# Near-key product of one token tile moved from VectorE to GpSimd in the attention section

A Trainium2 kernel in raw Bass, reviewed for correctness before it was run.

## The reference

~~~python
import numpy as np
import jax
import jax.numpy as jnp
def _softmax(x, axis=-1):
    return jax.nn.softmax(x, axis=axis)
def _gelu(x):
    return jax.nn.gelu(x, approximate=True)
def _silu(x):
    return jax.nn.silu(x)
def _sigmoid(x):
    return jax.nn.sigmoid(x)
def _layernorm(x, axis=-1, eps=1e-05):
    m = jnp.mean(x, axis=axis, keepdims=True)
    v = jnp.var(x, axis=axis, keepdims=True)
    return (x - m) / jnp.sqrt(v + eps)
def _scatter_add(tgt, idx, src, axis=0):
    return tgt.at[idx].add(src)
def _segment_sum(src, seg, n):
    return jax.ops.segment_sum(src, seg, n)
kernel_name = 'mk_vit_tower_d1_tok_img768_r4_afa6cb'
def setup_inputs(seed: int=0):
    np.random.seed(seed)
    _w = jnp.asarray
    def _rec_inputs():
        import jax
        import jax.numpy as jnp
        _rk = jax.random.key(seed)
        x = -0.000348323 + 0.999952 * jax.random.normal(jax.random.fold_in(_rk, 1), (8, 3, 128, 128), jnp.float32)
        return x
    x = _rec_inputs()
    def _L0_tok_setup():
        import jax, jax.numpy as jnp
        import numpy as np
        PATCH = 16
        DIM = 192
        LN_EPS = 1e-05
        def _spt_forward(x, ln_gamma, ln_beta, w, b):
            B, C, H, W = x.shape
            p = PATCH
            x_right = jnp.pad(x, ((0, 0), (0, 0), (0, 0), (1, 0)))[:, :, :, :-1]
            x_left = jnp.pad(x, ((0, 0), (0, 0), (0, 0), (0, 1)))[:, :, :, 1:]
            x_down = jnp.pad(x, ((0, 0), (0, 0), (1, 0), (0, 0)))[:, :, :-1, :]
            x_up = jnp.pad(x, ((0, 0), (0, 0), (0, 1), (0, 0)))[:, :, 1:, :]
            xc = jnp.concatenate((x, x_right, x_left, x_down, x_up), axis=1)
            C5 = 5 * C
            h, wgrid = (H // p, W // p)
            tokens = xc.reshape(B, C5, h, p, wgrid, p)
            tokens = tokens.transpose(0, 2, 4, 3, 5, 1)
            tokens = tokens.reshape(B, h * wgrid, p * p * C5)
            mean = jnp.mean(tokens, axis=-1, keepdims=True)
            var = jnp.var(tokens, axis=-1, keepdims=True)
            normed = (tokens - mean) * jax.lax.rsqrt(var + LN_EPS) * ln_gamma + ln_beta
            return jnp.einsum('bnd,de->bne', normed, w) + b
        key = jax.random.key(seed)
        k1, k2 = jax.random.split(key)
        B, C, H, W = (32, 3, 96, 96)
        patch_dim = PATCH * PATCH * 5 * C
        x = jax.random.normal(k1, (B, C, H, W), dtype=jnp.float32)
        ln_gamma = jnp.ones((patch_dim,), dtype=jnp.float32)
        ln_beta = jnp.zeros((patch_dim,), dtype=jnp.float32)
        w = jax.random.normal(k2, (patch_dim, DIM), dtype=jnp.float32) * patch_dim ** (-0.5)
        b = jnp.zeros((DIM,), dtype=jnp.float32)
        return {'x': x, 'ln_gamma': ln_gamma, 'ln_beta': ln_beta, 'w': w, 'b': b}
    _L0_tok_all = _L0_tok_setup()
    _L0_tok_in = {k: v for k, v in _L0_tok_all.items() if k in ('ln_gamma', 'ln_beta', 'w', 'b')}
    del _L0_tok_all
    def _L0_attn_setup():
        import jax, jax.numpy as jnp
        import numpy as np
        B, S, D = (2, 512, 192)
        H, STRIDE = (12, 8)
        HD = D // H
        def _stride_mask(S, stride, causal):
            i = jnp.arange(S)[:, None]
            j = jnp.arange(S)[None, :]
            strided = j % stride == 0
            if causal:
                strided = strided & (j <= i)
            return strided | (j == i) | (j == i - 1)
        key = jax.random.key(seed)
        k0, k1, k2 = jax.random.split(key, 3)
        x = jax.random.normal(k0, (B, S, D), dtype=jnp.float32)
        qkv_w = jax.random.normal(k1, (3 * D, D), dtype=jnp.float32) * 0.02
        qkv_b = jnp.zeros((3 * D,), dtype=jnp.float32)
        out_w = jax.random.normal(k2, (D, D), dtype=jnp.float32) * 0.02
        out_b = jnp.zeros((D,), dtype=jnp.float32)
        return {'x': x, 'qkv_w': qkv_w, 'qkv_b': qkv_b, 'out_w': out_w, 'out_b': out_b}
    _L0_attn_all = _L0_attn_setup()
    _L0_attn_in = {k: v for k, v in _L0_attn_all.items() if k in ('qkv_w', 'qkv_b', 'out_w', 'out_b')}
    del _L0_attn_all
    def _L0_ffn_setup():
        import jax, jax.numpy as jnp
        import numpy as np
        E, C, F, K = (8, 192, 768, 2)
        key = jax.random.key(seed)
        k0, k1, k2, k3 = jax.random.split(key, 4)
        B, T = (8, 512)
        return {'x': jax.random.normal(k0, (B, T, C), jnp.float32), 'router_w': jax.random.normal(k1, (E, C), jnp.float32) * 0.02, 'w1': jax.random.normal(k2, (E, C, F), jnp.float32) * 0.02, 'b1': jnp.zeros((E, F), jnp.float32), 'w2': jax.random.normal(k3, (E, F, C), jnp.float32) * 0.02, 'b2': jnp.zeros((E, C), jnp.float32)}
    _L0_ffn_all = _L0_ffn_setup()
    _L0_ffn_in = {k: v for k, v in _L0_ffn_all.items() if k in ('router_w', 'w1', 'b1', 'w2', 'b2')}
    del _L0_ffn_all
    return {'x': x, 'L0_tok_ln_gamma': _L0_tok_in['ln_gamma'], 'L0_tok_ln_beta': _L0_tok_in['ln_beta'], 'L0_tok_w': _L0_tok_in['w'], 'L0_tok_b': _L0_tok_in['b'], 'L0_attn_qkv_w': _L0_attn_in['qkv_w'], 'L0_attn_qkv_b': _L0_attn_in['qkv_b'], 'L0_attn_out_w': _L0_attn_in['out_w'], 'L0_attn_out_b': _L0_attn_in['out_b'], 'L0_ffn_router_w': _L0_ffn_in['router_w'], 'L0_ffn_w1': _L0_ffn_in['w1'], 'L0_ffn_b1': _L0_ffn_in['b1'], 'L0_ffn_w2': _L0_ffn_in['w2'], 'L0_ffn_b2': _L0_ffn_in['b2']}
def reference(x, L0_tok_ln_gamma, L0_tok_ln_beta, L0_tok_w, L0_tok_b, L0_attn_qkv_w, L0_attn_qkv_b, L0_attn_out_w, L0_attn_out_b, L0_ffn_router_w, L0_ffn_w1, L0_ffn_b1, L0_ffn_w2, L0_ffn_b2):
    import jax
    import jax.numpy as jnp
    def _L0_tok_ref(x, ln_gamma, ln_beta, w, b):
        import jax, jax.numpy as jnp
        import numpy as np
        PATCH = 16
        DIM = 192
        LN_EPS = 1e-05
        def _spt_forward(x, ln_gamma, ln_beta, w, b):
            B, C, H, W = x.shape
            p = PATCH
            x_right = jnp.pad(x, ((0, 0), (0, 0), (0, 0), (1, 0)))[:, :, :, :-1]
            x_left = jnp.pad(x, ((0, 0), (0, 0), (0, 0), (0, 1)))[:, :, :, 1:]
            x_down = jnp.pad(x, ((0, 0), (0, 0), (1, 0), (0, 0)))[:, :, :-1, :]
            x_up = jnp.pad(x, ((0, 0), (0, 0), (0, 1), (0, 0)))[:, :, 1:, :]
            xc = jnp.concatenate((x, x_right, x_left, x_down, x_up), axis=1)
            C5 = 5 * C
            h, wgrid = (H // p, W // p)
            tokens = xc.reshape(B, C5, h, p, wgrid, p)
            tokens = tokens.transpose(0, 2, 4, 3, 5, 1)
            tokens = tokens.reshape(B, h * wgrid, p * p * C5)
            mean = jnp.mean(tokens, axis=-1, keepdims=True)
            var = jnp.var(tokens, axis=-1, keepdims=True)
            normed = (tokens - mean) * jax.lax.rsqrt(var + LN_EPS) * ln_gamma + ln_beta
            return jnp.einsum('bnd,de->bne', normed, w) + b
        return _spt_forward(x, ln_gamma, ln_beta, w, b)
    def _L0_attn_ref(x, qkv_w, qkv_b, out_w, out_b):
        import jax, jax.numpy as jnp
        import numpy as np
        B, S, D = (2, 512, 192)
        H, STRIDE = (12, 8)
        HD = D // H
        def _stride_mask(S, stride, causal):
            i = jnp.arange(S)[:, None]
            j = jnp.arange(S)[None, :]
            strided = j % stride == 0
            if causal:
                strided = strided & (j <= i)
            return strided | (j == i) | (j == i - 1)
        Bx, Sx, Dx = x.shape
        qkv = x @ qkv_w.T + qkv_b
        qkv = qkv.reshape(Bx, Sx, 3, H, HD)
        q, k, v = jnp.transpose(qkv, (2, 0, 3, 1, 4))
        scale = HD ** (-0.5)
        attn = jnp.einsum('bhid,bhjd->bhij', q, k) * scale
        mask = _stride_mask(Sx, STRIDE, True)
        attn = jnp.where(mask[None, None], attn, -jnp.inf)
        a = jax.nn.softmax(attn, axis=-1)
        a = jnp.nan_to_num(a, nan=0.0)
        out = jnp.einsum('bhij,bhjd->bhid', a, v)
        out = jnp.transpose(out, (0, 2, 1, 3)).reshape(Bx, Sx, Dx)
        return out @ out_w.T + out_b
    def _L0_ffn_ref(x, router_w, w1, b1, w2, b2):
        import jax, jax.numpy as jnp
        import numpy as np
        E, C, F, K = (8, 192, 768, 2)
        B, T, Cc = x.shape
        flat = x.reshape(-1, Cc)
        logits = flat @ router_w.T
        probs = jax.nn.softmax(logits.astype(jnp.float32), axis=-1)
        top_w, top_i = jax.lax.top_k(probs, K)
        top_w = (top_w / top_w.sum(-1, keepdims=True)).astype(x.dtype)
        out = jnp.zeros_like(flat)
        for e in range(E):
            w_e = jnp.sum(top_w * (top_i == e), axis=-1)[:, None]
            h = jax.nn.gelu(flat @ w1[e] + b1[e], approximate=False)
            out = out + w_e * (h @ w2[e] + b2[e])
        return out.reshape(B, T, Cc)
    h = _L0_tok_ref(x, L0_tok_ln_gamma, L0_tok_ln_beta, L0_tok_w, L0_tok_b)
    h = h + _L0_attn_ref(_layernorm(h, axis=-1), L0_attn_qkv_w, L0_attn_qkv_b, L0_attn_out_w, L0_attn_out_b)
    h = h + _L0_ffn_ref(_layernorm(h, axis=-1), L0_ffn_router_w, L0_ffn_w1, L0_ffn_b1, L0_ffn_w2, L0_ffn_b2)
    return h
_drawn_inputs = setup_inputs
def setup_inputs(seed=0):
    import zlib
    import numpy as np
    out = dict(_drawn_inputs(seed))
    spreads = {'L0_tok_ln_gamma': (1.0, 0.2),
     'L0_tok_ln_beta': (0.0, 0.1),
     'L0_tok_b': (0.0, 0.1),
     'L0_attn_qkv_b': (0.0, 0.288),
     'L0_attn_out_b': (0.0, 0.1),
     'L0_ffn_b1': (0.0, 0.39),
     'L0_ffn_b2': (0.0, 0.1)}
    factors = {}
    for name, (base, spread) in spreads.items():
        noise = np.random.default_rng([zlib.crc32(name.encode()), seed]).standard_normal(out[name].shape)
        drawn = base * np.exp(spread * noise) if base else spread * noise
        out[name] = jnp.asarray(drawn.astype(out[name].dtype))
    for name, factor in factors.items():
        out[name] = (out[name] * factor).astype(out[name].dtype)
    return out
~~~

## The kernel before

This version passed the check below.

Parts that the change does not touch are left out, as marked.

~~~python
from contextlib import ExitStack
import concourse.bass as bass
from concourse import mybir
F32 = mybir.dt.float32
F32R = mybir.dt.float32r
U32 = mybir.dt.uint32
ALU = mybir.AluOpType
ACT = mybir.ActivationFunctionType
AX_X = mybir.AxisListType.X
P = 128
PATCH = 16
LN_EPS = 1e-5
HEADS = 12
STRIDE = 8
NEG = -1e30
def vit_tower(nc, x, tok_gamma, tok_beta, tok_w, tok_b, qkv_w, qkv_b, out_w, out_b,
              router_w, w1, b1, w2, b2, out):
    B, C, IMG, _ = x.shape
    D = tok_w.shape[1]
    E, _, F = w1.shape
    GRID = IMG // PATCH
    S = GRID * GRID
    T = B * S
    TT = T // P
    HD = D // HEADS
    NK = S // STRIDE
    SHIFTS = 5
    FEAT = SHIFTS * C * PATCH * PATCH
    QR = PATCH // 2
    REM = D - P
    FC = F // P
    SPAN = 3 * D + D + E
    OUT0, ROUT0 = 3 * D, 4 * D
    WROWS = 96
    HALO = 112
    NX = 8
    LMH = 2 * D + 2
    HIGH0 = D + 2
    STAGE = 2 * F + FC * D
    assert (D, HD, S, T, E, F) == (192, 16, 64, 512, 8, 768)
    with ExitStack() as ctx:
        def sb(name, shape, dt=F32):
            return ctx.enter_context(nc.sbuf_tensor(name, shape, dt))
        def sem(name):
            return ctx.enter_context(nc.semaphore(name))
        ps = ctx.enter_context(nc.psum_tensor("ps", [P, 8, 512], F32))
# ... lines 47 to 123 left out
        nt = sb("nt", [P, 4, T], F32R)
        qkv = shifted[:, 0:TT * 5 * D].rearrange("p (t n) -> p t n", t=TT)
        kv = qkv[:, :, D:].rearrange("p t (s n) -> p t s n", s=2)
        vbd = shifted[:, TT * 5 * D:TT * 5 * D + B * D].rearrange("p (b n) -> p b n", b=B)
        G, TG = 2, 2 * P
        prod = halo[:, 0:4 * D].rearrange("p (r s n) -> p r s n", r=2, s=2)
        part_sum = [a.rearrange("p (r t n) -> p r t n", r=2, t=2) for a in (halo[:, 4 * D:8 * D], raw[:, 8 * D:12 * D])]
        ptsb = halo[0:WROWS, 3 * T:4 * T]
# ... lines 132 to 135 left out
        NS = NK + 2
# ... lines 137 to 148 left out
        NG = 4
# ... lines 150 to 181 left out
        s_vps, s_vbd = sem("s_vps"), sem("s_vbd")
        s_tok, s_vtok, s_qk = sem("s_tok"), sem("s_vtok"), sem("s_qk")
        s_prod, s_near, s_sps, s_sc, s_mx, s_sub, s_exp = (
            sem(n) for n in ("s_prod", "s_near", "s_sps", "s_sc", "s_mx", "s_sub", "s_exp"))
        s_rden, s_ptps, s_pt, s_pv, s_pvn, s_o = (
            sem(n) for n in ("s_rden", "s_ptps", "s_pt", "s_pv", "s_pvn", "s_o"))
        s_ao = sem("s_ao")
        s_at, s_ahi, s_alo, s_op, s_h2 = (sem(n) for n in ("s_at", "s_ahi", "s_alo", "s_op", "s_h2"))
        s_n2t, s_n2hi, s_n2lo = sem("s_n2t"), sem("s_n2hi"), sem("s_n2lo")
        s_rt, s_gmax, s_gsub, s_gexp, s_gtop, s_gidx, s_goh, s_gden, s_gate = (
            sem(n) for n in ("s_rt", "s_gmax", "s_gsub", "s_gexp", "s_gtop", "s_gidx", "s_goh", "s_gden", "s_gate"))
        s_gtps, s_gt, s_b2, s_acc0 = sem("s_gtps"), sem("s_gt"), sem("s_b2"), sem("s_acc0")
        s_mm1, s_gelu, s_ghi, s_glo, s_mm2 = (sem(n) for n in ("s_mm1", "s_gelu", "s_ghi", "s_glo", "s_mm2"))
        s_w1hi, s_w2hi, s_w1lo, s_w2lo = (sem(n) for n in ("s_w1hi", "s_w2hi", "s_w1lo", "s_w2lo"))
        s_acc = sem("s_acc")
        s_rl, s_rlsb = sem("s_rl"), sem("s_rlsb")
        s_b2add = sem("s_b2add")
        s_kst, s_ktsb, s_den, s_nv = sem("s_kst"), sem("s_ktsb"), sem("s_den"), sem("s_nv")
        s_ndup, s_vbias, s_row, s_aodup = sem("s_ndup"), sem("s_vbias"), sem("s_row"), sem("s_aodup")
        s_wbeta, s_meansq = sem("s_wbeta"), sem("s_meansq")
        s_nvp = sem("s_nvp")
        c_euler = sem("c_euler")
        s_first, d_prev = sem("s_first"), [sem(f"d_prev{t}") for t in range(TT)]
        s_evl, s_w1m, s_dve = sem("s_evl"), sem("s_w1m"), sem("s_dve")
        block = ctx.enter_context(nc.Block())
        XB = [1, 2, 3, 4, 5, 6]
        HB = [1, 2, 3, 4]
        WB = [5, 6, 5, 6]
        EMB0, SQB, UB, BETAB = 1, 7, 0, 7
        BETA0 = 300
        SQ0 = 256
        NTB, QB, KB, VB, SB = (5, 6), 7, 6, (6, 1, 2, 3), (4, 7)
        PTB, PVB, ATB, OB, N2B = (6, 2), (0, 1), (3, 4), (5, 6), (7, 4)
        RB = 5
        EARLY = 2
        LAG = 3
        HPB = [0, 1, 2, 3]
        GTB = HPB[(2 * FC - LAG - 1) % 4]
        AB = [4, 5, 6, 7]
        WGROUPS = [(0, 0, 4, 0), (1, 0, 4, 0), (0, 4, 4, 384), (1, 4, 4, 384)]
        XGROUPS = 2 * C
        def gather_halo(eng, k):
            px = img.rearrange("p c q (w x) -> p w c q x", x=PATCH)
            g = nc.vector
            q_edge = QR - 1 if k == 0 else 0
            g.tensor_copy(halo_g[:, k, 1:GRID, 0:3 * QR].rearrange("p w (c q) -> p w c q", c=C),
                          px[:, 0:GRID - 1, :, :, PATCH - 1]).then_inc(s_gather, 1)
            g.tensor_copy(halo_g[:, k, 0:GRID - 1, 3 * QR:6 * QR].rearrange("p w (c q) -> p w c q", c=C),
                          px[:, 1:GRID, :, :, 0]).then_inc(s_gather, 1)
            g.tensor_copy(halo_g[:, k, :, 64:HALO].rearrange("p w (c x) -> p w c x", c=C),
                          px[:, :, :, q_edge, :]).then_inc(s_gather, 1)
        GATHERS = 3
        def retile(copy_op, c):
            copy_op(tiles[c], img[:, c].rearrange("p q (w x) -> p w q x", x=PATCH)).then_inc(s_tile[c], 1)
        def split_low(pool, e, slot):
            st, ws = staged[slot], wsplit[slot]
            pool.wait_ge(s_w1hi, e * 2 + 1)
            nc.gpsimd.tensor_tensor(ws[:, W1L:W1L + F], st[:, 0:F], ws[:, W1H:W1H + F].bitcast(F32),
                                    ALU.subtract).then_inc(s_w1m, 1)
            pool.wait_ge(s_w1m, e + 1)
            pool.wait_ge(s_w1hi, e * 2 + 2)
            nc.gpsimd.tensor_tensor(ws[REM:P, W1R:W1R + F], st[REM:P, F:2 * F],
                                    ws[REM:P, W1R:W1R + F].bitcast(F32), ALU.subtract).then_inc(s_w1lo, 1)
            pool.wait_ge(s_w1lo, e + 1)
            pool.wait_ge(s_w2hi, e * 2 + 2)
            w2v = ws[:, W2S:].rearrange("p (c n) -> p c n", c=FC)
            nc.gpsimd.tensor_tensor(w2v[:, :, 0:D], st[:, 2 * F:].rearrange("p (c n) -> p c n", c=FC),
                                    w2v[:, :, D:].bitcast(F32), ALU.subtract).then_inc(s_w2lo, 1)
        def copy(o, a):
            return nc.scalar.activation(o, a, ACT.Copy)
        def split_high(slot, part):
            st, ws = staged[slot], wsplit[slot]
            if part < 2:
                to = (W1H, W1R)[part]
                copy(ws[:, to:to + F], st[:, part * F:(part + 1) * F]).then_inc(s_w1hi, 1)
            else:
                c = slice((part - 2) * FC // 2, (part - 1) * FC // 2)
                copy(ws[:, W2S:].rearrange("p (c n) -> p c n", c=FC)[:, c, D:],
                     st[:, 2 * F:].rearrange("p (c n) -> p c n", c=FC)[:, c]).then_inc(s_w2hi, 1)
        def small_dmas(sp):
            def every(ap):
                return ap.unsqueeze(0).broadcast_to([P, ap.shape[0]])
            sp.dma_start(wraw[:, 0:6, 0:D], qkv_w.rearrange("(n p) d -> p n d", p=WROWS)).then_inc(d_small, 16)
            sp.dma_start(wraw[:, 6:8, 0:D], out_w.rearrange("(n p) d -> p n d", p=WROWS)).then_inc(d_small, 16)
            sp.dma_start(wraw[0:E, 8, 0:D], router_w).then_inc(d_small, 16)
            sp.dma_start(b1raw[:], b1.rearrange("e (c p) -> (e c) p", p=P)).then_inc(d_small, 16)
            sp.dma_start(tokb_row[:], every(tok_b)).then_inc(d_rows, 16)
            sp.dma_start(qkvb_row[:], every(qkv_b)).then_inc(d_rows, 16)
            sp.dma_start(outb_row[:], every(out_b)).then_inc(d_rows, 16)
            for n, (o, m) in enumerate(((0, P), (P, REM), (D, P), (D + P, REM))):
                sp.dma_start(bqk[0:m, n:n + 1], qkv_b[o:o + m].unsqueeze(1),
                             allow_slow_non_contiguous=True).then_inc(d_bqk, 16)
            for rows, n, o in ((slice(0, P), 0, 2 * D), (slice(0, REM), 1, 2 * D + P), (slice(REM, P), 1, 2 * D + P)):
                sp.dma_start(bv[rows, n:n + 1], qkv_b[o:o + rows.stop - rows.start].unsqueeze(1),
                             allow_slow_non_contiguous=True).then_inc(d_bqk, 16)
            sp.dma_start(b2sb[:], b2).then_inc(d_bqk, 16)
        SMALL_DMAS, BQK_DMAS = 4, 8
        def triple(dst, x_of, w_of, x_stationary):
            order = ((0, 0), (0, 1), (1, 0), (2, 2), (3, 2)) if x_stationary else \
                ((0, 0), (1, 0), (0, 1), (2, 2), (3, 2))
            for n, (a, b) in enumerate(order):
                lhs, rhs = (x_of(a), w_of(b)) if x_stationary else (w_of(b), x_of(a))
                mm = nc.tensor.matmul(dst, lhs, rhs, start=(n == 0), stop=(n == 4))
            return mm
        HALO_W_DMAS = 3 * C
# ... lines 287 to 295 left out
        STAGE_DMAS = 4
        @block.sync
        def _(sp):
# ... lines 299 to 302 left out
            OFF = [0, 1, -1, PATCH, -PATCH]
# ... lines 304 to 324 left out
            for t in range(TT):
                sp.wait_ge(s_qk, t + 1)
                sp.wait_ge(s_vtok, t + 1)
                if t == 0:
                    sp.wait_ge(s_first, 1)
                sp.dma_start(kv[1:P, t, 1], kv[0:P - 1, t, 0]).then_inc(d_prev[t], 16)
                if t > 0:
                    sp.dma_start(kv[0:1, t, 1], kv[P - 1:P, t - 1, 0]).then_inc(d_prev[t], 16)
            with sp.Fori(1, E // 2) as i:
                for slot in range(2):
# ... lines 335 to 343 left out
        def _(pool):
            nc.gpsimd.memset(gb_nat[:, :, 2, :], 1.0).then_inc(c_ones, 1)
            step = [0]
            def then(ins):
                step[0] += 1
                ins.then_inc(c_pool, 1)
                pool.wait_ge(c_pool, step[0])
            then(nc.gpsimd.memset(band[:], 0.0))
            then(nc.gpsimd.affine_select(out=band[:], in_=band[:], compare_op=ALU.not_equal, fill=1.0,
                                         base=BAND0, pattern=[[-1, 432]], channel_multiplier=1))
            nc.gpsimd.tensor_copy(from_right[:], band[:, BAND0 + 1:BAND0 + 1 + P]).then_inc(c_band, 1)
            then(nc.gpsimd.tensor_copy(from_left[:], band[:, BAND0 - 1:BAND0 - 1 + P]))
            pool.wait_ge(c_band, 1)
            nc.gpsimd.memset(from_right[:, :].rearrange("p (q x) -> p q x", x=PATCH)[:, :, PATCH - 1:PATCH],
                             0.0).then_inc(c_shiftm, 1)
# ... lines 359 to 361 left out
            for pick, base, per in ((pick_left, PICK0 * PATCH, PATCH),
                                    (pick_right, PICK0 * PATCH - (PATCH - 1), PATCH),
                                    (pick_last, PICK0 - (P - PATCH), 1)):
                nc.gpsimd.affine_select(out=pick, in_=pick, compare_op=ALU.not_equal, fill=1.0, base=base,
                                        pattern=[[-per, PICKW]], channel_multiplier=1).then_inc(c_pick, 1)
            pool.wait_ge(c_pick, 3)
            nc.gpsimd.memset(pick_last[:, 0:PICK0], 0.0).then_inc(c_pick, 1)
            nc.gpsimd.memset(halo_g, 0.0).then_inc(c_gath0, 1)
# ... lines 370 to 396 left out
            then(nc.gpsimd.tensor_tensor(tri_p[:], tri[:],
                                         group8[:, :].unsqueeze(1).broadcast_to([P, NK, 8]), ALU.mult))
            then(nc.gpsimd.memset(near[:], 0.0))
            then(nc.gpsimd.affine_select(out=near[:], in_=near[:], compare_op=ALU.not_equal, fill=NEG,
                                         base=0, pattern=[[-1, 2], [-8, 16]], channel_multiplier=1))
            then(nc.gpsimd.affine_select(out=near[:, 1], in_=near[:, 1], compare_op=ALU.not_equal, fill=NEG,
                                         base=0, pattern=[[-S, 16]], channel_multiplier=1))
            for e in range(E):
                nc.gpsimd.memset(iota_e[:, e:e + 1], float(e)).then_inc(c_mask, 1)
            for c in range(1, C):
                pool.wait_ge(s_xsq, 2 * c + 2)
                for half in range(2):
                    if c > 1:
                        pool.wait_ge(s_sqsum, 2 * (c - 2) + half + 1)
                    nc.gpsimd.tensor_tensor(sq[:, 0, half], sq[:, 0, half], sq[:, c, half],
                                            ALU.add).then_inc(s_sqsum, 1)
            pool.wait_ge(s_hsq, 1)
            nc.gpsimd.tensor_tensor(sq_halo[0:HALO, 0], sq_halo[0:HALO, 0], sq_halo[0:HALO, 1],
                                    ALU.add).then_inc(s_sqsum, 1)
            split_low(pool, 0, 0)
            pool.wait_ge(s_wbeta, 4 * SHIFTS)
            pool.wait_ge(s_merge, 2 * C * SHIFTS)
            nc.gpsimd.memset(kv[0:1, 0, 1], 0.0).then_inc(s_first, 1)
            def rstd(which, g):
                pool.wait_ge(s_ve, which * G + g + 1)
                nc.gpsimd.tensor_tensor(rs[:, which, 2 * g:2 * g + 2], ve[:, which, 2 * g:2 * g + 2],
                                        neg_half[:, 0:2], ALU.pow).then_inc(s_rs, 1)
            pool.wait_ge(c_ones, 3)
            for g in range(G):
                ts = slice(2 * g, 2 * g + 2)
                pool.wait_ge(s_stat, g + 1)
                nc.gpsimd.tensor_tensor(st4[:, 5, ts], st4[:, 4, ts], neg_half[:, ts], ALU.pow).then_inc(s_pow, 1)
                if g == 0:
                    rstd(0, 0)
            rstd(0, 1)
            pool.wait_ge(s_row, 1)
            pool.wait_ge(s_h, TT)
            pool.wait_ge(s_watps, 4)
            nc.gpsimd.tensor_tensor(hb[:], h[:], const_row[:, :].unsqueeze(1).broadcast_to([P, TT, D]),
                                    ALU.add).then_inc(s_hb, 1)
            def near_values(g):
                ts = slice(2 * g, 2 * g + 2)
                pool.wait_ge(s_exp, g + 1)
                for s in range(2):
                    nc.gpsimd.tensor_tensor(part_sum[g][:, s].rearrange("p t (g d) -> p t g d", d=HD),
                                            kv[:, ts, s, D:].rearrange("p t (g d) -> p t g d", d=HD),
                                            pr[:, ts, NK + s].unsqueeze(3).broadcast_to([P, 2, HEADS, HD]),
                                            ALU.mult).then_inc(s_nvp, 1)
                pool.wait_ge(s_nvp, 2 * g + 2)
                nc.gpsimd.tensor_tensor(part_sum[g][:, 0], part_sum[g][:, 0], part_sum[g][:, 1],
                                        ALU.add).then_inc(s_nv, 1)
            pool.wait_ge(s_vtok, TT)
            near_values(0)
            near_values(1)
            rstd(1, 0)
            rstd(1, 1)
            pool.wait_ge(c_euler, 1)
            pool.wait_ge(s_gsub, 1)
            nc.gpsimd.tensor_tensor(gs[:, 1], euler[:], gs[:, 0], ALU.pow).then_inc(s_gexp, 1)
            split_low(pool, 1, 1)
            with pool.Fori(1, E // 2) as i:
                for slot in range(2):
                    split_low(pool, i * 2 + slot, slot)
        @block.scalar
        def _(act):
            gv = tok_gamma.rearrange("(h p k) -> p h k", h=2, k=SHIFTS * C)
            bv = tok_beta.rearrange("(h p k) -> p h k", h=2, k=SHIFTS * C)
            act.dma_start(gb_nat[:, :, 0, :], gv).then_inc(d_gb, 16)
            act.dma_start(gb_nat[:, :, 1, :], bv).then_inc(d_gb, 16)
            act.wait_ge(d_img, 16 * B)
            retile(copy, 1)
            for g in range(XGROUPS):
                c, wh = g // 2, g % 2
                act.wait_ge(s_xt, g + 1)
                src = ps[:, XB[g], :].rearrange("p (w r k) -> p k r w", w=4, k=2)
                for out_t, s_done in ((xh, s_xhi), (sq, s_xsq))[c == C - 1:]:
                    if out_t is xh:
                        dst = xh[:, c:2 * C:C, :]
                    else:
                        dst = sq[:, c]
                    dst = dst.rearrange("p k (r w) -> p k r w", w=GRID)[:, :, :, 4 * wh:4 * wh + 4]
                    nc.scalar.activation(dst, src, ACT.Copy if out_t is xh else ACT.Square).then_inc(s_done, 1)
            for k in range(2):
                for wh in range(2):
                    act.wait_ge(s_ht, 2 * k + wh + 1)
                    src = ps[:, HB[2 * k + wh], :].rearrange("p (w b y h) -> p h b y w", w=4, b=B, h=2)
                    dst = x_halo[:, k].rearrange("p (b y w) -> p b y w", b=B, y=GRID)[:, :, :, 4 * wh:4 * wh + 4]
                    copy(dst[0:64], src[0:64, k]).then_inc(s_hcopy, 1)
                    to, of = ((1, 0), (0, 1))[k]
                    rows = GRID - 1
                    copy(dst[64:HALO, :, to:to + rows], src[64:HALO, 1 - k, :, of:of + rows]).then_inc(s_hcopy, 1)
            act.wait_ge(s_hcopy, 8)
            act.wait_ge(s_hedge, 2)
            copy(xh[0:HALO, 2 * C:NX], x_halo[0:HALO]).then_inc(s_hhi, 1)
            nc.scalar.activation(sq_halo[0:HALO], x_halo[0:HALO], ACT.Square).then_inc(s_hsq, 1)
            act.wait_ge(d_small, 16 * SMALL_DMAS)
            copy(wraw[:, 0:8, D:], wraw[:, 0:8, P:D]).then_inc(s_wdup, 1)
            copy(wraw[0:E, 8, D:], wraw[0:E, 8, P:D]).then_inc(s_wdup, 1)
            for half in range(2):
# ... lines 496 to 499 left out
            for n, (rem, _, _, col) in enumerate(WGROUPS):
                act.wait_ge(s_watps, n + 1)
                width = 384 if col == 0 else SPAN - 384
                copy(wat[:, 2 if rem else 0, col:col + width], ps[:, WB[n], 0:width]).then_inc(s_wathi, 1)
                if n == 1:
                    act.wait_ge(d_stage[0], 16 * STAGE_DMAS)
# ... lines 506 to 522 left out
            def token_major(t):
                act.wait_ge(s_tok, t + 1)
                copy(kv[:, t, 0, D:], ps[:, 3 * (t % 2) + 2, 0:D]).then_inc(s_vtok, 1)
            def exponentials(g):
                act.wait_ge(s_sub, g + 1)
# ... lines 528 to 582 left out
        def _(pe):
# ... lines 584 to 633 left out
            def rows(ch):
                return slice(0, P if ch < 2 * C else HALO)
            def embed(ch, t):
                tok = slice(t * P, (t + 1) * P)
# ... lines 638 to 645 left out
            for s in range(SHIFTS):
                pe.wait_ge(d_wsh[0][s], 16)
                for c in range(C - 1):
                    nc.tensor.matmul(ps[:, BETAB, 0:D], gb[:, 0, s, C + c:C + c + 1].broadcast_to([P, P]),
                                     wsh[:, s, 0, c * D:(c + 1) * D], start=(s + c == 0), stop=False)
            pe.wait_ge(s_hcopy, 8)
# ... lines 652 to 660 left out
            for k in range(2):
                nc.tensor.matmul(ps[:, BETAB, 0:D], gb_halo[0:HALO, k, 1:2].broadcast_to([HALO, P]),
                                 w_halo[0:HALO, k], start=False, stop=(k == 1))
            def small_transposes(groups):
# ... lines 665 to 680 left out
            for t in range(TT):
                tok = slice(t * P, (t + 1) * P)
                for n in range(3):
                    lhs = sq[:, 0, n, tok] if n < 2 else sq_halo[0:HALO, 0, tok]
                    rhs = mcol[:, n, :] if n < 2 else ones_f[0:HALO, 0:2]
                    mm = nc.tensor.matmul(ps[:, SQB, SQ0 + 2 * t:SQ0 + 2 * t + 2], lhs, rhs,
                                          start=(n == 0), stop=(n == 2))
# ... lines 688 to 722 left out
            for n, (col, part) in enumerate(((0, 0), (0, 1), (1, 2))):
                mm = nc.tensor.matmul(ps[:, UB, 0:D], bv[:, col:col + 1].broadcast_to([P, P]),
                                      wat[:, part, OUT0:OUT0 + D].bitcast(F32), start=(n == 0), stop=(n == 2))
            mm.then_inc(s_vbias, 1)
# ... lines 727 to 734 left out
            def token_major(t):
                b0 = 3 * (t % 2)
                if t >= 2:
                    pe.wait_ge(s_qk, t - 1)
                    pe.wait_ge(s_vtok, t - 1)
                own = slice(t * P, (t + 1) * P)
# ... lines 741 to 787 left out
            repeated_v(2)
            pe.wait_ge(s_qk, TT)
            pe.wait_ge(s_vtok, TT)
            repeated_v(3)
# ... lines 792 to 864 left out
            def steps(i, last):
                for j in range(2 * FC):
                    if j % FC == FC - 1:
                        layer2(i, j)
                    if j + LAG < 2 * FC:
                        layer1(i, j + LAG)
                    elif not last:
                        layer1(i + 1, j + LAG - 2 * FC)
                    if j % FC < FC - 1:
# ... lines 874 to 886 left out
        def _(dve):
# ... lines 888 to 904 left out
            nc.vector.tensor_copy(wlmh[:, 0:2 * C, D:D + 2].rearrange("p (h c) k -> p h c k", h=2),
                                  mcol[:, :, :].unsqueeze(2).broadcast_to([P, 2, C, 2])).then_inc(s_m, 1)
            dve.wait_ge(c_ones, 3)
            nc.vector.tensor_copy(wlmh[0:HALO, 2 * C:NX, D:D + 2],
# ... lines 909 to 931 left out
            for half in range(2):
                for s in range(SHIFTS):
                    dve.wait_ge(d_wsh[half][s], 16)
                    for c in range(C):
# ... lines 936 to 938 left out
                        if s == 0:
                            ins = nc.vector.tensor_scalar(dst, src, gam, None, ALU.mult)
                        else:
                            dve.wait_ge(s_merge, half * C * SHIFTS + (s - 1) * C + c + 1)
                            ins = nc.vector.scalar_tensor_tensor(out=dst, in0=src, scalar=gam, in1=dst,
                                                                 op0=ALU.mult, op1=ALU.add)
                        ins.then_inc(s_merge, 1)
                if half == 1:
                    dve.wait_ge(d_halo_w, 16 * HALO_W_DMAS)
                    for k in range(2):
                        nc.vector.tensor_scalar(wm_halo[0:HALO, k], w_halo[0:HALO, k], gb_halo[0:HALO, k, 0:1],
                                                None, ALU.mult).then_inc(s_merge, 1)
                dve.wait_ge(s_whi, half + 1)
                ch = slice(half * C, half * C + C)
# ... lines 953 to 970 left out
            def small_low_parts(groups):
                for n in groups:
                    rem, _, _, col = WGROUPS[n]
                    width = 384 if col == 0 else SPAN - 384
                    dve.wait_ge(s_wathi, n + 1 + (n == 3))
                    rows = slice(REM, P) if rem else slice(0, P)
                    tt(wat[rows, 2 if rem else 1, col:col + width], ps[rows, WB[n], 0:width],
                       wat[rows, 2 if rem else 0, col:col + width].bitcast(F32), ALU.subtract).then_inc(s_watlo, 1)
            def beta_rows(s, count):
                last = C - 1
                for half, c, before in ((1, last, 2), (1, 0, 4), (0, last, 2), (1, 1, 4)):
                    src, bet = wsh[:, s, half, c * D:(c + 1) * D], gb[:, half, s, C + c:C + c + 1]
                    if s == 0 and half == 1:
                        ins = nc.vector.tensor_scalar(w_beta[:, c], src, bet, None, ALU.mult)
                    else:
                        dve.wait_ge(s_wbeta, count + 1 - before)
                        ins = nc.vector.scalar_tensor_tensor(out=w_beta[:, c], in0=src, scalar=bet, in1=w_beta[:, c],
                                                             op0=ALU.mult, op1=ALU.add)
                    ins.then_inc(s_wbeta, 1)
                    count += 1
# ... lines 991 to 996 left out
            dve.wait_ge(s_sumsq, 1)
            nc.vector.tensor_scalar(st4[:, 1], ps[:, SQB, SQ0:SQ0 + 2 * TT:2], 1.0 / FEAT, None, ALU.mult)\
                .then_inc(s_meansq, 1)
            dve.wait_ge(s_emb, 1)
# ... lines 1001 to 1007 left out
            def patch_statistics(g):
                ts = slice(2 * g, 2 * g + 2)
                dve.wait_ge(s_emb, g + 2)
                link(nc.vector.tensor_scalar(st4[:, 0, ts].unsqueeze(2), ps[:, EMB0 + 2 * g:EMB0 + 2 * g + 2, D:D + 1],
                                             -1.0 / FEAT, None, ALU.mult))
                dve.wait_ge(s_meansq, 1)
                link(tt(st4[:, 2, ts], st4[:, 0, ts], st4[:, 0, ts], ALU.mult))
                link(tt(st4[:, 3, ts], st4[:, 1, ts], st4[:, 2, ts], ALU.subtract))
                nc.vector.tensor_scalar(st4[:, 4, ts], st4[:, 3, ts], LN_EPS, None, ALU.add).then_inc(s_stat, 1)
            def less_mean(g):
                for t in (2 * g, 2 * g + 1):
                    nc.vector.scalar_tensor_tensor(out=t_a[:, t], in0=u_sum[:], scalar=st4[:, 0, t:t + 1],
                                                   in1=ps[:, EMB0 + t, HIGH0:LMH], op0=ALU.mult,
                                                   op1=ALU.add).then_inc(s_t1, 1)
                for t in (2 * g, 2 * g + 1):
                    dve.wait_ge(s_t1, t + 1)
                    tt(t_a[:, t], t_a[:, t], ps[:, EMB0 + t, 0:D], ALU.add).then_inc(s_t2, 1)
            def embedding(g):
                dve.wait_ge(s_pow, g + 1)
                for t in (2 * g, 2 * g + 1):
                    dve.wait_ge(s_t2, t + 1)
                    nc.vector.scalar_tensor_tensor(out=h[:, t], in0=t_a[:, t], scalar=st4[:, 5, t:t + 1],
                                                   in1=bias_row[:], op0=ALU.mult, op1=ALU.add).then_inc(s_h, 1)
            def statistics(which, g, src, ready, count):
                for t in (2 * g, 2 * g + 1):
                    dve.wait_ge(ready, count(t))
                    nc.vector.bn_stats(bn[:, which, t], src[:, t]).then_inc(s_bn, 1)
                for t in (2 * g, 2 * g + 1):
                    dve.wait_ge(s_bn, which * TT + t + 1)
                    nc.vector.bn_aggr(mv[:, which, t], bn[:, which, t]).then_inc(s_mv, 1)
                dve.wait_ge(s_mv, which * TT + 2 * g + 2)
                nc.vector.tensor_scalar(ve[:, which, 2 * g:2 * g + 2].unsqueeze(2), mv[:, which, 2 * g:2 * g + 2, 1:2],
                                        LN_EPS, None, ALU.add).then_inc(s_ve, 1)
            def normalised(which, g, src, dst):
                dve.wait_ge(s_rs, which * G + g + 1)
                for t in (2 * g, 2 * g + 1):
                    nc.vector.tensor_scalar(dst[:, t, 0:D], src[:, t], mv[:, which, t, 0:1],
                                            rs[:, which, t:t + 1], ALU.subtract, ALU.mult).then_inc(s_n, 1)
            def low_parts(g, hi_ready, banks, dst, done):
                dve.wait_ge(hi_ready, g + 1)
                cols = slice(g * TG, (g + 1) * TG)
                tt(dst[:, 1:4:2, cols], ps[:, banks[g], :].rearrange("p (k t) -> p k t", k=2),
                   dst[:, 0:4:2, cols].bitcast(F32), ALU.subtract).then_inc(done, 1)
            patch_statistics(0)
            dve.wait_ge(s_beta, 1)
            less_mean(0)
            bias()
            dve.wait_ge(s_urow, 2)
            embedding(0)
            statistics(0, 0, h, s_h, lambda t: t + 1)
            patch_statistics(1)
            less_mean(1)
            normalised(0, 0, h, n1)
            embedding(1)
            low_parts(0, s_nhi, NTB, nt, s_nlo)
            statistics(0, 1, h, s_h, lambda t: t + 1)
            normalised(0, 1, h, n1)
            dve.wait_ge(s_vbias, 1)
            tt(const_row[:], ps[:, UB, 0:D], outb_row[:], ALU.add).then_inc(s_row, 1)
            low_parts(1, s_nhi, NTB, nt, s_nlo)
            def biased_q_k(t):
                dve.wait_ge(s_tok, t + 1)
                tt(qkv[:, t, 0:2 * D], ps[:, 3 * (t % 2), 0:2 * D], qkvb_row[:, 0:2 * D], ALU.add).then_inc(s_qk, 1)
            def near_scores(t):
                dve.wait_ge(s_qk, t + 1)
                dve.wait_ge(d_prev[t], 16 * (1 if t == 0 else 2))
                tt(prod[:, t % 2], kv[:, t, :, 0:D], qkv[:, t, 0:D].unsqueeze(1).broadcast_to([P, 2, D]),
                   ALU.mult).then_inc(s_prod, 1)
                dve.wait_ge(s_prod, t + 1)
                nc.vector.tensor_reduce(sc[:, t, NK:],
                                        prod[:, t % 2].rearrange("p s (g d) -> p s g d", d=HD), AX_X,
                                        ALU.add).then_inc(s_near, 1)
            def key_blocks():
                dve.wait_ge(s_ktsb, 2)
                for kbd, m, n, gs_ in ((kbd_a, P, 0, 8), (kbd_b, REM, 1, 4)):
                    tt(kbd[0:m],
                       kts[0:m, n].rearrange("p (b j) -> p b j", b=B).unsqueeze(2).broadcast_to([m, B, gs_, NK]),
                       head_of_row[0:m, 0:gs_].unsqueeze(1).unsqueeze(3).broadcast_to([m, B, gs_, NK]),
                       ALU.mult).then_inc(s_kbd, 1)
            def v_blocks(n):
                dve.wait_ge(s_vps, n + 1)
                tt(vbd[0:WROWS, 2 * n:2 * n + 2].rearrange("p b (g d) -> p b g d", d=HD),
                   ps[0:WROWS, VB[n], 0:2 * D].rearrange("p (b g d) -> p b g d", b=2, d=HD),
                   head_of_key[0:WROWS, :].unsqueeze(1).unsqueeze(3).broadcast_to([WROWS, 2, HEADS, HD]),
                   ALU.mult).then_inc(s_vbd, 1)
            def scores(g):
                ts = slice(2 * g, 2 * g + 2)
                m4 = mask[:, :].unsqueeze(1).unsqueeze(3).broadcast_to([P, 2, NS, HEADS])
                dve.wait_ge(s_sps, g + 1)
                dve.wait_ge(s_near, 2 * g + 2)
                tt(sc[:, ts, 0:NK], ps[:, SB[g], 0:2 * HEADS * NK]
                   .rearrange("p (t g j) -> p t j g", t=2, j=NK), m4[:, :, 0:NK], ALU.add).then_inc(s_sc, 1)
                tt(sc[:, ts, NK:], sc[:, ts, NK:], m4[:, :, NK:], ALU.add).then_inc(s_sc, 1)
                dve.wait_ge(s_sc, 2 * g + 2)
                nc.vector.tensor_reduce(mx[:, ts], sc[:, ts].rearrange("p t s g -> p t g s"), AX_X,
                                        ALU.max).then_inc(s_mx, 1)
                dve.wait_ge(s_mx, g + 1)
                tt(sc[:, ts], sc[:, ts], mx[:, ts].unsqueeze(2).broadcast_to([P, 2, NS, HEADS]),
                   ALU.subtract).then_inc(s_sub, 1)
            def denominators(g):
                ts = slice(2 * g, 2 * g + 2)
                dve.wait_ge(s_exp, g + 1)
                link(nc.vector.tensor_reduce(den[:, ts], pr[:, ts].rearrange("p t s g -> p t g s"), AX_X, ALU.add))
                nc.vector.reciprocal(rden[:, ts], den[:, ts]).then_inc(s_rden, 1)
            def outputs(g):
                ts = slice(2 * g, 2 * g + 2)
                acc_g = part_sum[g]
                dve.wait_ge(s_pv, g + 1)
                dve.wait_ge(s_nv, g + 1)
                tt(acc_g[:, 1], acc_g[:, 0], ps[:, PVB[g], 0:2 * D].rearrange("p (t n) -> p t n", t=2),
                   ALU.add).then_inc(s_pvn, 1)
                dve.wait_ge(s_pvn, g + 1)
                dve.wait_ge(s_rden, g + 1)
                tt(ao[:, ts, 0:D].rearrange("p t (g d) -> p t g d", d=HD),
                   acc_g[:, 1].rearrange("p t (g d) -> p t g d", d=HD),
                   rden[:, ts].unsqueeze(3).broadcast_to([P, 2, HEADS, HD]), ALU.mult).then_inc(s_ao, 1)
            biased_q_k(0)
            key_blocks()
# ... lines 1126 to 1166 left out
            def their_experts():
# ... lines 1168 to 1170 left out
                link(nc.vector.tensor_copy(topf[:], topi[:]))
                iota3 = iota_e[:, :].unsqueeze(1).broadcast_to([P, TT, E])
                for n in range(2):
                    link(tt(oh[:, n], iota3, topf[:, :, n:n + 1].broadcast_to([P, TT, E]), ALU.is_equal))
            def gate_values():
                dve.wait_ge(s_gexp, 1)
                link(nc.vector.tensor_scalar(gs[:, 0], gs[:, 1], 1.0, None, ALU.add))
                link(nc.vector.reciprocal(gs[:, 2], gs[:, 0]))
                link(tt(gs[:, 3], gs[:, 1], gs[:, 2], ALU.mult))
                for n in range(2):
                    link(tt(oh[:, n], oh[:, n], gs[:, 2 + n].unsqueeze(2).broadcast_to([P, TT, E]), ALU.mult))
                tt(gates[:], oh[:, 0], oh[:, 1], ALU.add).then_inc(s_gate, 1)
                dve.wait_ge(s_gate, 1)
# ... lines 1184 to 1194 left out
            def add_expert(e):
                for t0 in range(0, TT, 2):
                    for t in (t0, t0 + 1):
                        dve.wait_ge(s_mm2, e * (FC * TT) + (FC - 1) * TT + t + 1)
                        nc.vector.scalar_tensor_tensor(out=t_a[:, t], in0=ps[:, AB[t], 0:D],
                                                       scalar=gates[:, t, bass.ds(e, 1)], in1=acc[:, t],
                                                       op0=ALU.mult, op1=ALU.add).then_inc(s_evl, 1)
                    for t in (t0, t0 + 1):
                        dve.wait_ge(s_evl, e * TT + t + 1)
                        nc.vector.scalar_tensor_tensor(out=acc[:, t], in0=ps[:, AB[t], D:2 * D],
                                                       scalar=gates[:, t, bass.ds(e, 1)], in1=t_a[:, t],
                                                       op0=ALU.mult, op1=ALU.add).then_inc(s_acc, 1)
            def pair(i, last):
                for slot in range(2):
                    for j in range(LAG, FC + LAG):
                        if j == FC + LAG - 2:
                            if last and slot == 1:
                                add_biases()
                            add_expert(i * 2 + slot)
                        if not (last and slot == 1 and j >= FC):
                            low_hidden(i, slot * FC + j)
            dve.wait_ge(s_rl, 2)
# ... lines 1217 to 1226 left out
_INS = ["x", "L0_tok_ln_gamma", "L0_tok_ln_beta", "L0_tok_w", "L0_tok_b", "L0_attn_qkv_w", "L0_attn_qkv_b",
        "L0_attn_out_w", "L0_attn_out_b", "L0_ffn_router_w", "L0_ffn_w1", "L0_ffn_b1", "L0_ffn_w2", "L0_ffn_b2"]
def kernel(**inputs):
# ... lines 1230 to 1234 left out
    for name in _INS:
        a = np.ascontiguousarray(inputs[name])
        arrays[f"in_{name}"] = a
        args.append(nc.dram_tensor(f"in_{name}", a.shape, mybir.dt.from_np(a.dtype), kind="ExternalInput").ap())
# ... lines 1239 to 1241 left out
    out = nc.dram_tensor("out", (b, s, d), F32, kind="ExternalOutput").ap()
# ... lines 1243 to 1246 left out
~~~

## The change

The strided attention multiplies each token tile's queries by its own key and the previous key before a reduction over the head dimension. The change factors that multiply into `near_products`, callable for either engine, and gives tile 2 to GpSimd through `POOL_PRODUCTS`, so that VectorE has one less wide product in a busy stretch. Both engines wait for the biased q/k, the previous-row DMA and, from tile 2 on, the reduction that frees the two-slot `prod` buffer. The reductions stay on VectorE and still wait on `s_prod`.

~~~diff
--- before.py
+++ after.py
@@ -232,8 +232,16 @@
                           px[:, :, :, q_edge, :]).then_inc(s_gather, 1)
         GATHERS = 3
         def retile(copy_op, c):
             copy_op(tiles[c], img[:, c].rearrange("p q (w x) -> p w q x", x=PATCH)).then_inc(s_tile[c], 1)
+        POOL_PRODUCTS = (2,)
+        def near_products(eng, ops, t):
+            eng.wait_ge(s_qk, t + 1)
+            eng.wait_ge(d_prev[t], 16 * (1 if t == 0 else 2))
+            if t >= 2:
+                eng.wait_ge(s_near, t - 1)
+            ops.tensor_tensor(prod[:, t % 2], kv[:, t, :, 0:D], qkv[:, t, 0:D].unsqueeze(1).broadcast_to([P, 2, D]),
+                              ALU.mult).then_inc(s_prod, 1)
         def split_low(pool, e, slot):
             st, ws = staged[slot], wsplit[slot]
             pool.wait_ge(s_w1hi, e * 2 + 1)
             nc.gpsimd.tensor_tensor(ws[:, W1L:W1L + F], st[:, 0:F], ws[:, W1H:W1H + F].bitcast(F32),
@@ -444,8 +452,10 @@
                                             ALU.mult).then_inc(s_nvp, 1)
                 pool.wait_ge(s_nvp, 2 * g + 2)
                 nc.gpsimd.tensor_tensor(part_sum[g][:, 0], part_sum[g][:, 0], part_sum[g][:, 1],
                                         ALU.add).then_inc(s_nv, 1)
+            for t in POOL_PRODUCTS:
+                near_products(pool, nc.gpsimd, t)
             pool.wait_ge(s_vtok, TT)
             near_values(0)
             near_values(1)
             rstd(1, 0)
@@ -1068,12 +1078,10 @@
             def biased_q_k(t):
                 dve.wait_ge(s_tok, t + 1)
                 tt(qkv[:, t, 0:2 * D], ps[:, 3 * (t % 2), 0:2 * D], qkvb_row[:, 0:2 * D], ALU.add).then_inc(s_qk, 1)
             def near_scores(t):
-                dve.wait_ge(s_qk, t + 1)
-                dve.wait_ge(d_prev[t], 16 * (1 if t == 0 else 2))
-                tt(prod[:, t % 2], kv[:, t, :, 0:D], qkv[:, t, 0:D].unsqueeze(1).broadcast_to([P, 2, D]),
-                   ALU.mult).then_inc(s_prod, 1)
+                if t not in POOL_PRODUCTS:
+                    near_products(dve, nc.vector, t)
                 dve.wait_ge(s_prod, t + 1)
                 nc.vector.tensor_reduce(sc[:, t, NK:],
                                         prod[:, t % 2].rearrange("p s (g d) -> p s g d", d=HD), AX_X,
                                         ALU.add).then_inc(s_near, 1)
~~~

## The check

The check is the build for the chip, then a run in the instruction-level simulator with its race detector on. The run must end, and the outputs must be finite and agree with the reference within bounds. The ways it can end:

A. it passes
B. a data race: two accesses to the same memory (SBUF, PSUM or DRAM) that nothing orders, a PSUM bank conflict among them
C. a semaphore race: a wait that different increments can meet, or an increment or clear that is not ordered with a wait and can change what the wait sees
D. deadlock or hang: instructions wait on each other for ever, whether the build finds the cycle, the simulator stops, or the run times out
E. NaN or inf turns up in an output or on the way
F. wrong values: finite, but they differ from the reference by more than the check allows
G. a read of memory that was never written or still holds another tile's data, or an access out of bounds
H. the build refuses the kernel: no space, an operand or instruction that the hardware rules do not allow, or a check of the builder such as low-precision accumulation
I. the chip stops the program with an error

## The review, before the run

**Inputs of the Pool product.** Tile 2 reads `qkv[:, 2, 0:D]` and `kv[:, 2, :, 0:D]`. VectorE writes q and the own key in `biased_q_k(2)`, covered by `s_qk >= 3`. Two DMAs write the previous key, covered by `d_prev[2] >= 32`, the full total of both. Safe.

**The `prod` slots.** Tile 2 reuses slot 0, which `near_scores(0)` reduced. Pool waits `s_near >= 1`, and only VectorE's in-order reductions increment `s_near`. Tile 3 on VectorE waits `s_near >= 2` before overwriting slot 1. The reuse hazard is closed. `prod` covers columns 0 to 768 of `halo`, `part_sum[0]` covers 768 to 1536, and `ptsb` starts at 3*512 = 1536, so the visible views do not overlap.

**Earlier users of `halo`.** The image-halo work precedes the embedding. `s_qk >= 3` comes after it through PE and VectorE, so Pool inherits that order.

**Deadlock.** Pool's new waits need `biased_q_k(2)`, SP's two DMAs and `reduce(0)`. No visible code makes any of these depend on Pool's later `near_values`. `outputs(0)` waits for `s_nv`, but it also needs the softmax of tiles 0 and 1 first. No cycle is visible.

**Legality and numerics.** This is an SBUF-only fp32 `tensor_tensor` with broadcast, a form Pool already uses in `near_values`. The GPSIMD page of the Trainium skill gives each core its own 16 partitions, and this product stays within partitions. Its tile-2 inputs come from VectorE and DMA, so no Pool-to-Pool dependency arises.

**The counter `s_prod`.** This deserves the least trust. Before the change one in-order engine made all four increments, so `s_prod >= t + 1` meant product t. Now products 0, 1 and 3 come from VectorE and product 2 from Pool, on the same semaphore.

- `s_prod >= 1`: Pool cannot have incremented yet, because it waits for `reduce(0)`. Safe.
- `s_prod >= 2`, before `reduce(1)`: VectorE's product 1 should supply the second increment. Pool's conditions are `s_qk >= 3`, `d_prev[2] >= 32` and `s_near >= 1`, and none of them names product 1. After `reduce(0)` the count is 1, and product 1 or product 2 may make it 2. If Pool's comes first, `reduce(1)` is released while slot 1 may still be in flight.
- `s_prod >= 3`: VectorE must have issued products 0 and 1, and product 3 comes later in its stream. All three increments are needed. Safe.
- `s_prod >= 4`: all four are needed. Safe.

The wait for 2 is harmless if `biased_q_k(2)` follows `near_scores(1)` in VectorE's stream, because then `s_qk >= 3` would imply product 1. Those calls are in omitted lines. PE's `token_major(2)` waits only for `s_qk >= 1` and `s_vtok >= 1`, so tile 2 can be ready early. The row-shift DMA for tile 1 has about 2 µs of fixed cost by the DMA page of the skill. A tuned order would therefore bias tile 2 before blocking on `d_prev[1]`. In that order nothing separates Pool's increment from VectorE's wait for 2.

Timing probably hides this. VectorE's 384-element product should finish before Pool's slower one, so the values would likely be right. A detector that judges by ordering would still object. Elsewhere the code uses separate counters, such as `s_tile[c]` and `d_prev[t]`. A separate semaphore for Pool's product, or a wait for `s_near >= 2` before it, would close the hole.

Chances: A 25%, B 7%, C 60%, D 3%, E 0.5%, F 2%, G 1%, H 1%, I 0.5%.

Forecast: C

## The result

The version failed with a semaphore race.

~~~text
SemaphoreRace: Pool (I-321) increments semaphore 181:s_prod from 2 to 3 and is not ordered after DVE (I-1903)'s wait for it >= 2, which can be met by DVE (I-1901) (incremented it to 2) and also by this update: on hardware the wait may pass after either.
~~~

## The repair

A later version passed the same check. Against the failing version:

~~~diff
--- before.py
+++ after.py
@@ -191,19 +191,19 @@
         s_rt, s_gmax, s_gsub, s_gexp, s_gtop, s_gidx, s_goh, s_gden, s_gate = (
             sem(n) for n in ("s_rt", "s_gmax", "s_gsub", "s_gexp", "s_gtop", "s_gidx", "s_goh", "s_gden", "s_gate"))
         s_gtps, s_gt, s_b2, s_acc0 = sem("s_gtps"), sem("s_gt"), sem("s_b2"), sem("s_acc0")
         s_mm1, s_gelu, s_ghi, s_glo, s_mm2 = (sem(n) for n in ("s_mm1", "s_gelu", "s_ghi", "s_glo", "s_mm2"))
         s_w1hi, s_w2hi, s_w1lo, s_w2lo = (sem(n) for n in ("s_w1hi", "s_w2hi", "s_w1lo", "s_w2lo"))
         s_acc = sem("s_acc")
         s_rl, s_rlsb = sem("s_rl"), sem("s_rlsb")
         s_b2add = sem("s_b2add")
         s_kst, s_ktsb, s_den, s_nv = sem("s_kst"), sem("s_ktsb"), sem("s_den"), sem("s_nv")
-        s_ndup, s_vbias, s_row, s_aodup = sem("s_ndup"), sem("s_vbias"), sem("s_row"), sem("s_aodup")
+        s_ndup, s_vbias, s_row, s_aodup, s_prodp = sem("s_ndup"), sem("s_vbias"), sem("s_row"), sem("s_aodup"), sem("s_prodp")
         s_wbeta, s_meansq = sem("s_wbeta"), sem("s_meansq")
         s_nvp = sem("s_nvp")
         c_euler = sem("c_euler")
         s_first, d_prev = sem("s_first"), [sem(f"d_prev{t}") for t in range(TT)]
         s_evl, s_w1m, s_dve = sem("s_evl"), sem("s_w1m"), sem("s_dve")
         block = ctx.enter_context(nc.Block())
         XB = [1, 2, 3, 4, 5, 6]
         HB = [1, 2, 3, 4]
         WB = [5, 6, 5, 6]
@@ -228,25 +228,25 @@
                           px[:, 0:GRID - 1, :, :, PATCH - 1]).then_inc(s_gather, 1)
             g.tensor_copy(halo_g[:, k, 0:GRID - 1, 3 * QR:6 * QR].rearrange("p w (c q) -> p w c q", c=C),
                           px[:, 1:GRID, :, :, 0]).then_inc(s_gather, 1)
             g.tensor_copy(halo_g[:, k, :, 64:HALO].rearrange("p w (c x) -> p w c x", c=C),
                           px[:, :, :, q_edge, :]).then_inc(s_gather, 1)
         GATHERS = 3
         def retile(copy_op, c):
             copy_op(tiles[c], img[:, c].rearrange("p q (w x) -> p w q x", x=PATCH)).then_inc(s_tile[c], 1)
         POOL_PRODUCTS = (2,)
-        def near_products(eng, ops, t):
+        def near_products(eng, ops, t, done):
             eng.wait_ge(s_qk, t + 1)
             eng.wait_ge(d_prev[t], 16 * (1 if t == 0 else 2))
             if t >= 2:
                 eng.wait_ge(s_near, t - 1)
             ops.tensor_tensor(prod[:, t % 2], kv[:, t, :, 0:D], qkv[:, t, 0:D].unsqueeze(1).broadcast_to([P, 2, D]),
-                              ALU.mult).then_inc(s_prod, 1)
+                              ALU.mult).then_inc(done, 1)
         def split_low(pool, e, slot):
             st, ws = staged[slot], wsplit[slot]
             pool.wait_ge(s_w1hi, e * 2 + 1)
             nc.gpsimd.tensor_tensor(ws[:, W1L:W1L + F], st[:, 0:F], ws[:, W1H:W1H + F].bitcast(F32),
                                     ALU.subtract).then_inc(s_w1m, 1)
             pool.wait_ge(s_w1m, e + 1)
             pool.wait_ge(s_w1hi, e * 2 + 2)
             nc.gpsimd.tensor_tensor(ws[REM:P, W1R:W1R + F], st[REM:P, F:2 * F],
                                     ws[REM:P, W1R:W1R + F].bitcast(F32), ALU.subtract).then_inc(s_w1lo, 1)
@@ -448,19 +448,19 @@
                 for s in range(2):
                     nc.gpsimd.tensor_tensor(part_sum[g][:, s].rearrange("p t (g d) -> p t g d", d=HD),
                                             kv[:, ts, s, D:].rearrange("p t (g d) -> p t g d", d=HD),
                                             pr[:, ts, NK + s].unsqueeze(3).broadcast_to([P, 2, HEADS, HD]),
                                             ALU.mult).then_inc(s_nvp, 1)
                 pool.wait_ge(s_nvp, 2 * g + 2)
                 nc.gpsimd.tensor_tensor(part_sum[g][:, 0], part_sum[g][:, 0], part_sum[g][:, 1],
                                         ALU.add).then_inc(s_nv, 1)
             for t in POOL_PRODUCTS:
-                near_products(pool, nc.gpsimd, t)
+                near_products(pool, nc.gpsimd, t, s_prodp)
             pool.wait_ge(s_vtok, TT)
             near_values(0)
             near_values(1)
             rstd(1, 0)
             rstd(1, 1)
             pool.wait_ge(c_euler, 1)
             pool.wait_ge(s_gsub, 1)
             nc.gpsimd.tensor_tensor(gs[:, 1], euler[:], gs[:, 0], ALU.pow).then_inc(s_gexp, 1)
             split_low(pool, 1, 1)
@@ -1074,20 +1074,22 @@
             normalised(0, 1, h, n1)
             dve.wait_ge(s_vbias, 1)
             tt(const_row[:], ps[:, UB, 0:D], outb_row[:], ALU.add).then_inc(s_row, 1)
             low_parts(1, s_nhi, NTB, nt, s_nlo)
             def biased_q_k(t):
                 dve.wait_ge(s_tok, t + 1)
                 tt(qkv[:, t, 0:2 * D], ps[:, 3 * (t % 2), 0:2 * D], qkvb_row[:, 0:2 * D], ALU.add).then_inc(s_qk, 1)
             def near_scores(t):
                 if t not in POOL_PRODUCTS:
-                    near_products(dve, nc.vector, t)
-                dve.wait_ge(s_prod, t + 1)
+                    near_products(dve, nc.vector, t, s_prod)
+                    dve.wait_ge(s_prod, t + 1 if t < 2 else t)
+                else:
+                    dve.wait_ge(s_prodp, 1)
                 nc.vector.tensor_reduce(sc[:, t, NK:],
                                         prod[:, t % 2].rearrange("p s (g d) -> p s g d", d=HD), AX_X,
                                         ALU.add).then_inc(s_near, 1)
             def key_blocks():
                 dve.wait_ge(s_ktsb, 2)
                 for kbd, m, n, gs_ in ((kbd_a, P, 0, 8), (kbd_b, REM, 1, 4)):
                     tt(kbd[0:m],
                        kts[0:m, n].rearrange("p (b j) -> p b j", b=B).unsqueeze(2).broadcast_to([m, B, gs_, NK]),
                        head_of_row[0:m, 0:gs_].unsqueeze(1).unsqueeze(3).broadcast_to([m, B, gs_, NK]),
~~~

## Which parts matter

Each of these was run through the same check:

- only the part of the repair at lines 200 to 200 (from `s_ndup, s_vbias, s_row, s_aodup = sem("s_ndup"), sem("s_vbias"), sem("`) of the failing version: failed with a semaphore race, as before
- the repair without its part at lines 243 to 243 (from `ALU.mult).then_inc(s_prod, 1)`) of the failing version: failed with a semaphore race, as before

## Why

**The fault.** The change lets two engines increment `s_prod` while VectorE still reads it as a count of products finished in tile order. `near_products` ends in `.then_inc(s_prod, 1)` for either engine, and `POOL_PRODUCTS = (2,)` sends tile 2 to Pool. `near_scores` keeps `dve.wait_ge(s_prod, t + 1)`. In the earlier version one in-order engine made all four increments, so count t + 1 meant that product t was done.

**How the message arises.** The wait `t + 1` equals 2 only in `near_scores(1)`, so the message's wait guards the reduction of tile 1. Pool's only product is tile 2. Immediately before it, in `near_products`, Pool waits for three things:

- `s_qk >= 3`
- `d_prev[2] >= 32`
- `s_near >= 1`, from `if t >= 2: eng.wait_ge(s_near, t - 1)`

The third places Pool after the reduction of tile 0, so `s_prod` already stands at 1 or more. None of the three names product 1 or the wait that follows it.

In the failing run VectorE took the count from 1 to 2 and Pool took it from 2 to 3. In the other order Pool's increment would make the 2. The wait cannot tell the two apart, and the checker reports that without needing the bad order to occur.

`s_qk >= 3` would have ordered Pool behind the wait if `biased_q_k(2)` came after `near_scores(1)` in VectorE's stream. Those calls are in omitted lines. The message says Pool's update is not ordered after the wait, so `biased_q_k(2)` must come before `near_scores(1)`; this is an inference from the message.

The other thresholds hold. Only product 0 can supply the first increment, because Pool waits for the first reduction. In tile order, the waits for 3 and 4 each need every increment issued by then.

**The repair.** It gives Pool its own counter `s_prodp`, passed in as `done`.

- `s_prod` now receives only VectorE's products 0, 1 and 3, as counts 1, 2 and 3. The wait becomes `t + 1 if t < 2 else t`, so tile 3 waits for 3.
- Tile 2 waits for `s_prodp >= 1`, which only Pool's single product can meet.

Each wait is again met by exactly one set of increments, so this cures the fault and does not merely silence the check.

**What the runs of parts show.** Declaring `s_prodp` alone still fails with a semaphore race. The whole repair with `.then_inc(s_prod, 1)` left in place also fails so. Within this repair, moving Pool's increment off `s_prod` is therefore necessary, and the spare semaphore does nothing by itself. The changed waits must go with it: with the old waits, `near_scores(2)` would wait for `s_prod >= 3` when VectorE has issued only two products, and would hang (not run).

The input waits, the `s_near` wait and the tensor operands are the same in both versions.

**Not settled.** An extra `s_near >= 2` wait before Pool's product should also order it after VectorE's wait (not run). The run stopped at the race, so it does not show whether the failing version's values were right in the order that occurred.

## On a chip

It could do harm on a chip: if Pool's product completes before VectorE's product 1, the wait for 2 passes early and the reduction of tile 1 may read slot 1 of `prod` while it is still being written. The Trainium skill's page "VectorE: DVE Perf Modes" reports stale reads between consecutive Vector instructions on trn2 when no semaphore orders them, so sharing an engine does not protect this pair. How often the bad order would occur is not shown; in the failing run VectorE's increment came first.

## The review in hindsight

The review forecast C and named the cause. The deciding step was to work through each threshold of `s_prod` separately and ask which increments could meet it: "After `reduce(0)` the count is 1, and product 1 or product 2 may make it 2."

It also listed Pool's three preconditions and saw that "none of them names product 1". It stated one thing that could have rescued the code, `biased_q_k(2)` following `near_scores(1)`, and said that those calls were not visible. Its guess that tile 2 is biased earlier agrees with the message.

The remark "Timing probably hides this" fits the run, in which VectorE made the count 2 and Pool made it 3. The review still held that a detector judging by ordering would object. The separate semaphore it proposed is the repair that passed; its other proposal, waiting for `s_near >= 2`, was not run.

## What to carry to other kernels

When one instruction of a counted series moves to another engine, check every threshold on the series' semaphore again: once more than one engine makes the increments, a count need not stand for a particular instruction unless other waits hold back every increment that could take its place. For each wait, list all increments that could bring the count to its value, and look for a wait that holds back each unwanted one. Giving the moved instruction its own semaphore and renumbering the old waits passed here; declaring the new semaphore without moving the increment did not.
